# A change to a kernel

A Trainium2 kernel in Tile for eight cores. Each change is traced through the code before it is run; then its result is given, and at the end why.

## The inputs

From the reference program:

~~~python
kernel_name = 'mk_flamingo_gated_d1_seqx_r4_cf50c5'
~~~

The reference program's inputs, by name, type and shape, before any split over the cores:

~~~text
x: bfloat16 [8, 256, 512]
ctx_2048: bfloat16 [8, 256, 512]
g_xattn: bfloat16 [1]
g_ffn: bfloat16 [1]
L0_xattn_Wq: bfloat16 [512, 512]
L0_xattn_Wk: bfloat16 [128, 512]
L0_xattn_Wv: bfloat16 [128, 512]
L0_xattn_Wfc: bfloat16 [512, 512]
L0_xattn_bfc: bfloat16 [512]
L0_ffn_router_weight: bfloat16 [8, 512]
L0_ffn_sh_gate: bfloat16 [2048, 512]
L0_ffn_sh_up: bfloat16 [2048, 512]
L0_ffn_sh_down: bfloat16 [512, 2048]
L0_ffn_r_gate: bfloat16 [256, 512]
L0_ffn_r_up: bfloat16 [256, 512]
L0_ffn_r_down: bfloat16 [512, 256]
~~~

## The kernel

This version passes the check below. Lines that stand in the diff are not repeated here, as marked.

~~~python
from concourse import mybir
# ... lines 2 to 11 stand in the diff
        "ctx_2048": (ALL, None, None),
        "L0_xattn_Wfc": (ALL, None),
        "L0_ffn_sh_gate": (ALL, None),
        "L0_ffn_sh_up": (ALL, None),
        "L0_ffn_sh_down": (None, ALL),
        "L0_ffn_r_gate": (ALL, None),
        "L0_ffn_r_up": (ALL, None),
        "L0_ffn_r_down": (ALL, None),
    }
def kernel(tc, ins, outs):
# ... lines 22 to 27 stand in the diff
        ps = ctx.enter_context(tc.psum_pool(name="ps", bufs=1))
# ... lines 29 to 43 stand in the diff
        u_sb = T([128, 2, 512], BF, "u_sb")
        d_sb = T([128, 4, 256], BF, "d_sb")
        rg_sb = T([32, 512], BF, "rg_sb")
        ru_sb = T([32, 512], BF, "ru_sb")
        rd_sb = T([64, 256], BF, "rd_sb")
# ... lines 49 to 198 stand in the diff
            nc.gpsimd.tensor_copy(rgp[:, q].rearrange("p c (r n) -> p r c n", r=4), rgw[:, 4 * q:4 * q + 4])
# ... lines 200 to 268 stand in the diff
            nc.vector.tensor_scalar(nt[:], top[:, 0:1], -1.0, None, op0=OP.mult)
# ... lines 270 to 321 stand in the diff
~~~

## The check

Each version is built for the chip and then run in the instruction-level simulator with its race detector on. The run must end, and the outputs must be finite and agree with the reference within bounds. A version can fail by a data race, a semaphore race, a deadlock, NaN or inf, wrong values, a read of memory that it has not written, or a refusal by the build. The simulator fills memory that was never written with NaN and refuses most reads of bytes that still belong to an earlier tile. Tile gives a tile its slot at its first write; tiles of one tag take their slots in the order in which the code first writes them, while other ready work may be reordered; a deadlock over slots is found when the kernel is built. The race detector takes semaphore waits and drains, with what follows from them, as order. Queue order serves between TensorE's matmuls and transposes, except in the row-tile case below; on another engine it does not order a compute instruction's write after an earlier compute instruction's read, whatever the distance. It also counts as data races, when nothing orders them, two engines on one PSUM bank and 32-partition quadrant, reads included; two matmuls from different row tiles of one tiling mode into one bank and quadrant; and two Pool instructions in which different Q7 cores both read or both write the same 16 partitions, the cores being counted from each operand's start partition. A wait on an engine's compute instruction covers its earlier compute instructions. Most reads of SBUF or PSUM bytes last written under another tensor's name are refused, padding included.

## Change 1, to the kernel above

~~~diff
--- before.py
+++ after.py
@@ -2,10 +2,13 @@
 from concourse.masks import make_identity
 BF = mybir.dt.bfloat16
 F32 = mybir.dt.float32
+I32 = mybir.dt.int32
 AF = mybir.ActivationFunctionType
 OP = mybir.AluOpType
 AX = mybir.AxisListType
 ALL = ("core_a", "core_b", "hbm")
+SHIFT = 0.3
+S_LO, S_HI = 1e-30, 1e30
 def input_shard_spec():
     return {
         "x": (ALL, None, None),
@@ -22,6 +25,7 @@
     nc = tc.nc
     out = outs[0]
     from contextlib import ExitStack
+    PE, ACT, DVE = mybir.EngineType.PE, mybir.EngineType.Activation, mybir.EngineType.DVE
     with ExitStack() as ctx:
         cst = ctx.enter_context(tc.sbuf_pool(name="cst", bufs=1))
         wk = ctx.enter_context(tc.sbuf_pool(name="wk", bufs=2))
@@ -29,15 +33,17 @@
         def T(shape, dt, name):
             return cst.tile(shape, dt, name=name)
         def bank(tag, shape, dt=F32, bufs=1):
-            return ps.tile(shape, dt, name=tag, tag=tag, bufs=bufs)
-        S = lambda: bank("s", [128, 2, 512], bufs=2)
-        M = lambda shape, dt=F32: bank("m", shape, dt, bufs=1)
-        GU = lambda shape, dt=F32: bank("gu", shape, dt, bufs=2)
-        DN = lambda shape, dt=F32: bank("dn", shape, dt, bufs=1)
+            return ps.tile(list(shape), dt, name=tag, tag=tag, bufs=bufs)
+        SC = lambda shape=(128, 2, 512), dt=F32: bank("sc", shape, dt, bufs=2)
+        GU = lambda shape=(128, 512), dt=F32: bank("gu", shape, dt, bufs=2)
+        M = lambda shape=(128, 512), dt=F32: bank("m", shape, dt)
+        DN = lambda shape=(128, 512), dt=F32: bank("dn", shape, dt)
+        cs = lambda c: slice(c * 128, (c + 1) * 128)
+        ctx.enter_context(tc.manual_schedule(engines={PE, ACT, DVE}))
+        x_sb = T([128, 2, 512], BF, "x_sb")
         ctx_sb = T([128, 2, 512], BF, "ctx_sb")
         wk_sb = T([128, 512], BF, "wk_sb")
         wv_sb = T([128, 512], BF, "wv_sb")
-        x_sb = T([128, 2, 512], BF, "x_sb")
         wq_sb = T([128, 4, 512], BF, "wq_sb")
         fc_sb = T([64, 512], BF, "fc_sb")
         g_sb = T([128, 2, 512], BF, "g_sb")
@@ -49,150 +55,221 @@
         rt_sb = T([8, 512], BF, "rt_sb")
         bfc_sb = T([128, 512], BF, "bfc_sb")
         gx_sb = T([128, 2], BF, "gx_sb")
-        nc.sync.dma_start(out=ctx_sb[:], in_=ins["ctx_2048"][0].rearrange("(t p) d -> p t d", p=128))
-        nc.scalar.dma_start(out=x_sb[:], in_=ins["x"][0].rearrange("(t p) d -> p t d", p=128))
-        nc.sync.dma_start(out=wk_sb[:], in_=ins["L0_xattn_Wk"][:, :])
-        nc.scalar.dma_start(out=wq_sb[:], in_=ins["L0_xattn_Wq"].rearrange("(b p) d -> p b d", p=128))
-        nc.sync.dma_start(out=wv_sb[:], in_=ins["L0_xattn_Wv"][:, :])
-        nc.sync.dma_start(out=g_sb[:], in_=ins["L0_ffn_sh_gate"].rearrange("(b p) d -> p b d", p=128))
-        nc.sync.dma_start(out=u_sb[:], in_=ins["L0_ffn_sh_up"].rearrange("(b p) d -> p b d", p=128))
-        nc.sync.dma_start(out=fc_sb[:], in_=ins["L0_xattn_Wfc"][:, :])
-        nc.sync.dma_start(out=rg_sb[:], in_=ins["L0_ffn_r_gate"][:, :])
-        nc.sync.dma_start(out=ru_sb[:], in_=ins["L0_ffn_r_up"][:, :])
-        nc.sync.dma_start(out=d_sb[:], in_=ins["L0_ffn_sh_down"].rearrange("(b p) d -> p b d", p=128))
-        nc.sync.dma_start(out=rd_sb[:], in_=ins["L0_ffn_r_down"][:, :])
-        nc.sync.dma_start(out=rt_sb[:], in_=ins["L0_ffn_router_weight"][:, :])
-        nc.sync.dma_start(out=bfc_sb[:], in_=ins["L0_xattn_bfc"][:].partition_broadcast(128))
-        nc.sync.dma_start(out=gx_sb[:, 0:1], in_=ins["g_xattn"][:].partition_broadcast(128))
-        nc.sync.dma_start(out=gx_sb[:, 1:2], in_=ins["g_ffn"][:].partition_broadcast(128))
+        xv = ins["x"][0].rearrange("(t p) d -> p t d", p=128)
+        wqv = ins["L0_xattn_Wq"].rearrange("(b p) d -> p b d", p=128)
+        gv = ins["L0_ffn_sh_gate"].rearrange("(b p) d -> p b d", p=128)
+        uv = ins["L0_ffn_sh_up"].rearrange("(b p) d -> p b d", p=128)
+        sp, aq = nc.sync.dma_start, nc.scalar.dma_start
+        sp(out=x_sb[:, 0], in_=xv[:, 0])
+        aq(out=wq_sb[:, 0:2], in_=wqv[:, 0:2])
+        sp(out=ctx_sb[:], in_=ins["ctx_2048"][0].rearrange("(t p) d -> p t d", p=128))
+        aq(out=wk_sb[:], in_=ins["L0_xattn_Wk"][:, :])
+        sp(out=x_sb[:, 1], in_=xv[:, 1])
+        aq(out=wq_sb[:, 2:4], in_=wqv[:, 2:4])
+        sp(out=wv_sb[:], in_=ins["L0_xattn_Wv"][:, :])
+        sp(out=fc_sb[:], in_=ins["L0_xattn_Wfc"][:, :])
+        sp(out=rg_sb[:], in_=ins["L0_ffn_r_gate"][:, :])
+        sp(out=ru_sb[:], in_=ins["L0_ffn_r_up"][:, :])
+        sp(out=g_sb[:, 0], in_=gv[:, 0])
+        sp(out=u_sb[:, 0], in_=uv[:, 0])
+        sp(out=g_sb[:, 1], in_=gv[:, 1])
+        sp(out=u_sb[:, 1], in_=uv[:, 1])
+        sp(out=d_sb[:], in_=ins["L0_ffn_sh_down"].rearrange("(b p) d -> p b d", p=128))
+        sp(out=rd_sb[:], in_=ins["L0_ffn_r_down"][:, :])
+        sp(out=rt_sb[:], in_=ins["L0_ffn_router_weight"][:, :])
+        sp(out=gx_sb[:, 0:1], in_=ins["g_xattn"][:].partition_broadcast(128))
+        sp(out=gx_sb[:, 1:2], in_=ins["g_ffn"][:].partition_broadcast(128))
+        sp(out=bfc_sb[:], in_=ins["L0_xattn_bfc"][:].partition_broadcast(128))
         ident = T([128, 128], BF, "ident")
         make_identity(nc, ident[:])
+        mhalf = T([128, 1], F32, "mhalf")
+        nc.gpsimd.memset(mhalf[:], -0.5)
+        warm = T([128, 1], F32, "warm")
+        nc.scalar.activation(warm[:], mhalf[:], AF.Exp)
         ones = T([128, 128], BF, "ones")
-        nc.vector.memset(ones[:], 1.0)
+        nc.gpsimd.memset(ones[:], 1.0)
+        va = T([128, 2, 8, 32], BF, "va")
+        nc.gpsimd.memset(va[:].bitcast(F32), 0.0)
+        fcp = T([64, 2, 4, 4, 32], BF, "fcp")
+        nc.gpsimd.memset(fcp[:].bitcast(F32), 0.0)
+        for s in range(2):
+            nc.gpsimd.tensor_copy(fcp[:, s, :, :, 0:16], fc_sb[:, s * 256:(s + 1) * 256].rearrange("p (j h d) -> p h j d", j=4, h=4))
+        ak = T([128, 1], F32, "ak")
+        nc.vector.tensor_reduce(ak[:], ident[:].rearrange("p (j e) -> p j e", e=32)[:, :, 0:16], axis=AX.XY, op=OP.add)
+        al = T([128, 1], F32, "al")
+        nc.vector.tensor_scalar(al[:], ak[:], 2.0, -1.0, op0=OP.mult, op1=OP.add)
+        nk = T([128, 1], F32, "nk")
+        nc.vector.tensor_scalar(nk[:], ak[:], SHIFT, -SHIFT, op0=OP.mult, op1=OP.add)
         wqT = T([128, 4, 2, 4, 128], BF, "wqT")
         wkT = T([128, 4, 2, 128], BF, "wkT")
         wvT = T([128, 4, 128], BF, "wvT")
-        nc.gpsimd.memset(wkT[:], 0.0)
-        nc.gpsimd.memset(wqT[:], 0.0)
-        Mp = T([128, 2, 2, 4, 128], BF, "Mp")
-        nc.gpsimd.memset(Mp[:], 0.0)
-        va = T([128, 2, 8, 17], BF, "va")
-        nc.gpsimd.memset(va[:], 1.0)
-        mhalf = T([128, 1], F32, "mhalf")
-        nc.gpsimd.memset(mhalf[:], -0.5)
-        tg = T([128, 2], F32, "tg")
-        nc.scalar.activation(tg[:], gx_sb[:], AF.Tanh)
-        tgh = T([128, 1], F32, "tgh")
-        nc.vector.tensor_scalar(tgh[:], tg[:, 1:2], 0.5, None, op0=OP.mult)
-        ctxT = T([128, 4, 256], BF, "ctxT")
-        pt = GU([128, 4, 256], BF)
-        for c in range(4):
-            for t in range(2):
-                nc.tensor.transpose(pt[:, c, t * 128:(t + 1) * 128], ctx_sb[:, t, c * 128:(c + 1) * 128], ident[:])
-        nc.vector.tensor_copy(ctxT[:], pt[:])
-        pt = GU([128, 2, 4, 128], BF)
-        for c in range(4):
-            nc.tensor.transpose(pt[:, 0, c, :], wk_sb[:, c * 128:(c + 1) * 128], ident[:])
-        for c in range(4):
-            nc.tensor.transpose(pt[:, 1, c, :], wv_sb[:, c * 128:(c + 1) * 128], ident[:])
-        nc.vector.tensor_copy(
-            wkT[:].rearrange("p c s (j e) -> p c (s j) e", e=32)[:, :, :, 0:16],
-            pt[:, 0].rearrange("p c (g d) -> p c g d", d=16),
-        )
-        nc.vector.tensor_copy(wvT[:], pt[:, 1])
-        kT = T([128, 2, 256], BF, "kT")
-        pk = S()
-        for s in range(2):
-            for c in range(4):
-                nc.tensor.matmul(pk[:, s, 0:256], wkT[:, c, s, :], ctxT[:, c, :], start=(c == 0), stop=(c == 3))
-        nc.scalar.copy(kT[:], pk[:, :, 0:256])
-        pv = M([128, 2, 128])
-        for kt in range(2):
-            for c in range(4):
-                nc.tensor.matmul(pv[:, kt, :], ctxT[:, c, kt * 128:(kt + 1) * 128], wvT[:, c, :], start=(c == 0), stop=(c == 3))
-        nc.vector.tensor_copy(va[:, :, :, 0:16], pv[:].rearrange("p k (g d) -> p k g d", d=16))
-        def layernorm(dst, src, tagp):
+        def ln_stats(src, tagp):
             st = wk.tile([128, 6], F32, name=tagp + "st")
             nc.vector.bn_stats(st[:], src)
             mv = wk.tile([128, 2], F32, name=tagp + "mv")
             nc.vector.bn_aggr(mv[:], st[:])
-            rs = wk.tile([128, 1], F32, name=tagp + "rs")
             ve = wk.tile([128, 1], F32, name=tagp + "ve")
             nc.vector.tensor_scalar(ve[:], mv[:, 1:2], 1e-5, None, op0=OP.add)
+            rs = wk.tile([128, 1], F32, name=tagp + "rs")
             nc.gpsimd.tensor_tensor(rs[:], ve[:], mhalf[:], op=OP.pow)
+            return mv, rs
+        def ln_apply(dst, src, mv, rs):
             nc.vector.tensor_scalar(dst, src, mv[:, 0:1], rs[:], op0=OP.subtract, op1=OP.mult)
+        ctxT = T([128, 4, 256], BF, "ctxT")
         xn = T([128, 2, 512], BF, "xn")
-        for t in range(2):
-            layernorm(xn[:, t, :], x_sb[:, t, :], "l1")
-        xnT = T([128, 4, 256], BF, "xnT")
-        pt = GU([128, 4, 256], BF)
-        for c in range(4):
-            for t in range(2):
-                nc.tensor.transpose(pt[:, c, t * 128:(t + 1) * 128], xn[:, t, c * 128:(c + 1) * 128], ident[:])
-        nc.vector.tensor_copy(xnT[:], pt[:])
-        for b in range(4):
-            pt = GU([128, 4, 128], BF)
-            for c in range(4):
-                nc.tensor.transpose(pt[:, c, :], wq_sb[:, b, c * 128:(c + 1) * 128], ident[:])
+        xnT = T([128, 2, 4, 128], BF, "xnT")
+        kT = T([128, 2, 256], BF, "kT")
+        qT = T([128, 2, 2, 512], BF, "qT")
+        def wq_block(b, pt):
+            for c in range(4):
+                nc.tensor.transpose(pt[:, c, :], wq_sb[:, b, cs(c)], ident[:])
             for jj in range(2):
                 g = 2 * b + jj
                 s, j = g // 4, g % 4
-                nc.scalar.copy(
-                    wqT[:, :, s, :, 32 * j:32 * j + 16],
-                    pt[:, :, 64 * jj:64 * jj + 64].rearrange("p c (h d) -> p c h d", d=16),
-                )
-        qT = T([128, 2, 4, 256], BF, "qT")
-        for s in range(2):
-            for hp in range(2):
-                pq = S()
-                for i in range(2):
-                    hh = 2 * hp + i
-                    for c in range(4):
-                        nc.tensor.matmul(pq[:, i, 0:256], wqT[:, c, s, hh, :], xnT[:, c, :], start=(c == 0), stop=(c == 3))
-                nc.scalar.mul(qT[:, s, 2 * hp:2 * hp + 2, :], pq[:, :, 0:256], 0.25)
-        p1 = T([128, 1536], BF, "p1")
-        p2 = T([128, 1152], BF, "p2")
-        p3 = T([128, 1024], BF, "p3")
-        a1 = T([128, 8, 1536], BF, "a1")
-        a2 = T([128, 8, 1152], BF, "a2")
-        a3 = T([128, 8, 1024], BF, "a3")
+                for rep, cp in enumerate((nc.vector.tensor_copy, nc.scalar.copy)):
+                    o = 32 * j + 16 * rep
+                    cp(wqT[:, :, s, :, o:o + 16], pt[:, :, 64 * jj:64 * jj + 64].rearrange("p c (h d) -> p c h d", d=16))
+        def xn_T(t, pt, cp):
+            for c in range(4):
+                nc.tensor.transpose(pt[:, c, :], xn[:, t, cs(c)], ident[:])
+            cp(xnT[:, t], pt[:])
+        def q_proj(s, t, pq):
+            for hh in range(4):
+                for c in range(4):
+                    nc.tensor.matmul(pq[:, cs(hh)], wqT[:, c, s, hh, :], xnT[:, t, c, :], start=(c == 0), stop=(c == 3))
+            nc.scalar.activation(qT[:, s, t, :], pq[:], AF.Prelu, scale=0.25, alpha=al[:])
+        def k_proj(s, pk):
+            for c in range(4):
+                nc.tensor.matmul(pk[:], wkT[:, c, s, :], ctxT[:, c, :], start=(c == 0), stop=(c == 3))
+            km = wk.tile([128, 1], F32, name="km")
+            nc.vector.tensor_reduce(km[:], pk[:], axis=AX.X, op=OP.max, apply_absolute_value=True)
+            kb = wk.tile([128, 1], F32, name="kb")
+            nc.vector.tensor_tensor(kb[:], km[:], nk[:], op=OP.mult)
+            nc.vector.tensor_scalar(kT[:, s, :], pk[:], ak[:], kb[:], op0=OP.mult, op1=OP.add)
+        ln0 = ln_stats(x_sb[:, 0, :], "l1")
+        wq_block(0, GU((128, 4, 128), BF))
+        wq_block(1, GU((128, 4, 128), BF))
+        ln_apply(xn[:, 0, :], x_sb[:, 0, :], *ln0)
+        xn_T(0, M((128, 4, 128), BF), nc.vector.tensor_copy)
+        pt = SC((128, 4, 256), BF)
+        for c in range(4):
+            for t in range(2):
+                nc.tensor.transpose(pt[:, c, cs(t)], ctx_sb[:, t, cs(c)], ident[:])
+        nc.vector.tensor_copy(ctxT[:], pt[:])
+        pt = SC((128, 4, 128), BF)
+        for c in range(4):
+            nc.tensor.transpose(pt[:, c, :], wk_sb[:, cs(c)], ident[:])
+        wkv = wkT[:].rearrange("p c s (j e) -> p (c s j) e", e=32)
+        nc.vector.tensor_copy(wkv[:, :, 0:16], pt[:].rearrange("p c (g d) -> p (c g) d", d=16))
+        nc.scalar.copy(wkv[:, :, 16:32], pt[:].rearrange("p c (g d) -> p (c g) d", d=16))
+        q_proj(0, 0, DN())
+        k_proj(0, M((128, 256)))
+        ln1 = ln_stats(x_sb[:, 1, :], "l1")
+        ln_apply(xn[:, 1, :], x_sb[:, 1, :], *ln1)
+        P = [[T([128, 2, 4, 4, 128], BF, f"P{t}{s}") for s in range(2)] for t in range(2)]
+        oT = [[T([128, 4, 128], BF, f"oT{t}{s}") for s in range(2)] for t in range(2)]
+        den = T([128, 2, 4], F32, "den")
+        def p2_tile(t, s, k, mT=None):
+            kt, jp = k // 2, k % 2
+            sc = SC()
+            for i in range(2):
+                j = 2 * jp + i
+                r = slice(32 * j, 32 * j + 32)
+                nc.tensor.matmul(sc[:, i, :], kT[r, s, cs(kt)], qT[r, s, t, :], start=True, stop=(mT is None))
+                if mT is not None:
+                    nc.tensor.matmul(sc[:, i, :], ones[r, :], mT[r], start=False, stop=True)
+            nc.scalar.activation(P[t][s][:, kt, 2 * jp:2 * jp + 2].rearrange("p j h q -> p (j h q)"),
+                                 sc[:].rearrange("p i n -> p (i n)"), AF.Exp)
+        avst = {}
+        def av_mm(t, s, kt):
+            if kt == 0:
+                avst[t, s] = DN(), M()
+            od, ov = avst[t, s]
+            for o, w in ((od, lambda g: ones[:, 0:32]), (ov, lambda g: va[:, kt, g, :])):
+                for j in range(4):
+                    nc.tensor.matmul(o[32 * j:32 * j + 32, :], w(4 * s + j), P[t][s][:, kt, j].rearrange("p h q -> p (h q)"),
+                                     start=(kt == 0), stop=(kt == 1))
+        def av_norm(t, s, check=True):
+            od, ov = avst[t, s]
+            rc = wk.tile([128, 512], F32, name="rc")
+            nc.vector.reciprocal(rc[:], od[:])
+            nc.vector.tensor_tensor(oT[t][s][:].rearrange("p h q -> p (h q)"), ov[:], rc[:], op=OP.mult)
+            if check:
+                u = 2 * t + s
+                nc.vector.tensor_reduce(den[:, 0, u:u + 1], rc[:], axis=AX.X, op=OP.max)
+                nc.vector.tensor_reduce(den[:, 1, u:u + 1], rc[:], axis=AX.X, op=OP.min)
+        pA = T([128, 768], BF, "pA")
+        pB = T([128, 1024], BF, "pB")
+        pC = T([128, 1024], BF, "pC")
+        pD = T([128, 1152], BF, "pD")
+        aA = T([128, 8, 768], BF, "aA")
+        aB = T([128, 8, 1024], BF, "aB")
+        aC = T([128, 8, 1024], BF, "aC")
+        aD = T([128, 8, 1152], BF, "aD")
         rtT = T([128, 4, 8], BF, "rtT")
-        def tr_block(dst, srcs, n, eng):
-            pt = GU([128, len(srcs), n], BF)
+        def tr(dst, srcs, n, pool=None):
+            pt = (pool or GU)([128, n * len(srcs)], BF)
             for i, sap in enumerate(srcs):
-                nc.tensor.transpose(pt[:, i, :], sap, ident[0:sap.shape[0], 0:sap.shape[0]])
-            if eng == "v":
-                nc.vector.tensor_copy(dst, pt[:])
-            else:
-                nc.scalar.copy(dst, pt[:])
-        cs = lambda c: slice(c * 128, (c + 1) * 128)
-        tr_block(p1[:, 0:256].rearrange("p (c n) -> p c n", c=4), [fc_sb[:, cs(c)] for c in range(4)], 64, "a")
-        tr_block(p1[:, 256:768].rearrange("p (c n) -> p c n", c=4), [g_sb[:, 0, cs(c)] for c in range(4)], 128, "v")
-        tr_block(p1[:, 768:1280].rearrange("p (c n) -> p c n", c=4), [u_sb[:, 0, cs(c)] for c in range(4)], 128, "a")
-        tr_block(p1[:, 1280:1408].rearrange("p (c n) -> p c n", c=4), [rg_sb[:, cs(c)] for c in range(4)], 32, "v")
-        tr_block(p1[:, 1408:1536].rearrange("p (c n) -> p c n", c=4), [ru_sb[:, cs(c)] for c in range(4)], 32, "v")
-        tr_block(p2[:, 0:512].rearrange("p (c n) -> p c n", c=4), [g_sb[:, 1, cs(c)] for c in range(4)], 128, "v")
-        tr_block(p2[:, 512:1024].rearrange("p (c n) -> p c n", c=4), [u_sb[:, 1, cs(c)] for c in range(4)], 128, "a")
-        tr_block(p2[:, 1024:1152].rearrange("p (c n) -> p c n", c=2), [rd_sb[:, cs(c)] for c in range(2)], 64, "a")
-        for b in range(2):
-            tr_block(p3[:, b * 512:(b + 1) * 512].rearrange("p (c n) -> p c n", c=4),
-                     [d_sb[:, o, cs(b)] for o in range(4)], 128, "va"[b])
-        tr_block(rtT[:], [rt_sb[:, cs(c)] for c in range(4)], 8, "v")
-        with tc.collective(replica_groups=[list(range(8))], shared_outs=[a1[:], a2[:], a3[:]], sems=3) as cc:
-            for sem, a, p in zip(cc.sems, (a1, a2, a3), (p1, p2, p3)):
-                inc = cc.remote_dma_broadcast_einops(a[:], p[:], remote_sem=sem, repeat="R p f -> S p R f")
-                cc.wait_inc(sem, inc, acquire=[a[:]])
+                nc.tensor.transpose(pt[:, i * n:(i + 1) * n], sap, ident[0:sap.shape[0], 0:sap.shape[0]])
+            nc.vector.tensor_copy(dst, pt[:])
+        def send(a, p):
+            with tc.collective(replica_groups=[list(range(8))], shared_outs=[a[:]], sems=1) as cc:
+                inc = cc.remote_dma_broadcast_einops(a[:], p[:], remote_sem=cc.sems[0], repeat="R p f -> S p R f")
+                cc.wait_inc(cc.sems[0], inc, acquire=[a[:]])
+        fcv = lambda s, hh: fcp[:, s, hh].rearrange("p j e -> p (j e)")
+        p2_tile(0, 0, 0)
+        p2_tile(0, 0, 1)
+        tr(pA[:, 0:512], [fcv(s, hh) for s in range(2) for hh in range(4)], 64)
+        tr(pA[:, 512:768], [rg_sb[:, cs(c)] for c in range(4)] + [ru_sb[:, cs(c)] for c in range(4)], 32)
+        p2_tile(0, 0, 2)
+        tr(pB[:], [g_sb[:, 0, cs(c)] for c in range(4)] + [u_sb[:, 0, cs(c)] for c in range(4)], 128)
+        p2_tile(0, 0, 3)
+        wq_block(2, GU((128, 4, 128), BF))
+        wq_block(3, GU((128, 4, 128), BF))
+        q_proj(1, 0, DN())
+        k_proj(1, M((128, 256)))
+        p2_tile(0, 1, 0)
+        pt = GU([128, 4, 128], BF)
+        for c in range(4):
+            nc.tensor.transpose(pt[:, c, :], wv_sb[:, cs(c)], ident[:])
+        nc.vector.tensor_copy(wvT[:], pt[:])
+        pv = GU([128, 2, 128])
+        for kt in range(2):
+            for c in range(4):
+                nc.tensor.matmul(pv[:, kt, :], ctxT[:, c, cs(kt)], wvT[:, c, :], start=(c == 0), stop=(c == 3))
+        nc.vector.tensor_copy(va[:, :, :, 0:16], pv[:].rearrange("p k (g d) -> p k g d", d=16))
+        p2_tile(0, 1, 1)
+        av_mm(0, 0, 0)
+        av_mm(0, 0, 1)
+        p2_tile(0, 1, 2)
+        av_norm(0, 0)
+        tr(pC[:], [g_sb[:, 1, cs(c)] for c in range(4)] + [u_sb[:, 1, cs(c)] for c in range(4)], 128)
+        p2_tile(0, 1, 3)
+        xn_T(1, GU((128, 4, 128), BF), nc.vector.tensor_copy)
+        q_proj(0, 1, GU())
+        tr(pD[:, 0:1024], [d_sb[:, o, cs(b)] for b in range(2) for o in range(4)], 128)
+        tr(pD[:, 1024:1152], [rd_sb[:, cs(c)] for c in range(2)], 64)
+        tr(rtT[:].rearrange("p c n -> p (c n)"), [rt_sb[:, cs(c)] for c in range(4)], 8)
+        send(aA, pA)
+        send(aB, pB)
+        send(aC, pC)
+        send(aD, pD)
+        tg = T([128, 2], F32, "tg")
+        tgh = T([128, 1], F32, "tgh")
         bt = T([128, 512], F32, "bt")
         xb = T([128, 2, 512], F32, "xb")
+        nc.scalar.activation(tg[:], gx_sb[:], AF.Tanh)
+        nc.gpsimd.tensor_scalar(tgh[:], tg[:, 1:2], 0.5, None, op0=OP.mult)
         nc.gpsimd.tensor_scalar(bt[:], bfc_sb[:], tg[:, 0:1], None, op0=OP.mult)
         for t in range(2):
             nc.gpsimd.tensor_tensor(xb[:, t, :], x_sb[:, t, :], bt[:], op=OP.add)
-        fcw = a1[:, :, 0:256].rearrange("p r (c n) -> p r c n", c=4)
-        gw = [a1[:, :, 256:768].rearrange("p r (c n) -> p r c n", c=4), a2[:, :, 0:512].rearrange("p r (c n) -> p r c n", c=4)]
-        uw = [a1[:, :, 768:1280].rearrange("p r (c n) -> p r c n", c=4), a2[:, :, 512:1024].rearrange("p r (c n) -> p r c n", c=4)]
-        rgw = a1[:, :, 1280:1408].rearrange("p r (c n) -> p r c n", c=4)
-        ruw = a1[:, :, 1408:1536].rearrange("p r (c n) -> p r c n", c=4)
-        rdw = a2[:, :, 1024:1152].rearrange("p r (c n) -> p r c n", c=2)
+        cv = lambda a, o, c, n: a[:, :, o:o + c * n].rearrange("p r (c n) -> p r c n", c=c)
+        fcw = cv(aA, 0, 8, 64)
+        rgw, ruw = cv(aA, 512, 4, 32), cv(aA, 640, 4, 32)
+        gw = [cv(aB, 0, 4, 128), cv(aC, 0, 4, 128)]
+        uw = [cv(aB, 512, 4, 128), cv(aC, 512, 4, 128)]
+        dw = aD[:, :, 0:1024]
+        rdw = cv(aD, 1024, 2, 64)
         rgp = T([128, 2, 4, 128], BF, "rgp")
         rup = T([128, 2, 4, 128], BF, "rup")
         for q in range(2):
@@ -200,69 +277,31 @@
             nc.gpsimd.tensor_copy(rup[:, q].rearrange("p c (r n) -> p r c n", r=4), ruw[:, 4 * q:4 * q + 4])
         x1 = T([128, 2, 512], F32, "x1")
         xn2T = T([128, 2, 4, 128], BF, "xn2T")
-        def attention(t):
-            at = wk.tile([128, 512], BF, name="at")
-            for s in range(2):
-                for hp in range(2):
-                    for jp in range(2):
-                        sc = S()
-                        for jj in range(2):
-                            j = 2 * jp + jj
-                            for i in range(2):
-                                hh = 2 * hp + i
-                                nc.tensor.matmul(
-                                    sc[:, jj, i * 256:(i + 1) * 256],
-                                    qT[32 * j:32 * j + 32, s, hh, t * 128:(t + 1) * 128],
-                                    kT[32 * j:32 * j + 32, s, :], start=True, stop=True)
-                        nc.vector.tensor_reduce(
-                            Mp[:, t, s, 2 * hp:2 * hp + 2, :].rearrange("p h (j e) -> p j h e", e=32)[:, 2 * jp:2 * jp + 2, :, 0],
-                            sc[:].rearrange("p j (h k) -> p j h k", h=2), axis=AX.X, op=OP.max, negate=True)
-                pm = M([128, 4, 128], BF)
-                for hh in range(4):
-                    nc.tensor.transpose(pm[:, hh, :], Mp[:, t, s, hh, :], ident[:])
-                mT = wk.tile([128, 4, 128], BF, name="mT")
-                nc.scalar.copy(mT[:], pm[:])
-                P = wk.tile([128, 2, 4, 4, 128], BF, name="P")
-                for kt in range(2):
-                    for jp in range(2):
-                        sc = S()
-                        for jj in range(2):
-                            j = 2 * jp + jj
-                            r = slice(32 * j, 32 * j + 32)
-                            nc.tensor.matmul(sc[:, jj, :], kT[r, s, kt * 128:(kt + 1) * 128],
-                                             qT[r, s, :, t * 128:(t + 1) * 128], start=True, stop=False)
-                            nc.tensor.matmul(sc[:, jj, :], ones[r, :], mT[r], start=False, stop=True)
-                        nc.scalar.activation(P[:, kt, 2 * jp:2 * jp + 2].rearrange("p j h q -> p j (h q)"), sc[:], AF.Exp)
-                po = M([128, 16, 17])
-                for j in range(4):
-                    for hh in range(4):
-                        for kt in range(2):
-                            nc.tensor.matmul(po[:, 4 * j + hh, :], P[:, kt, j, hh, :], va[:, kt, 4 * s + j, :],
-                                             start=(kt == 0), stop=(kt == 1))
-                rc = wk.tile([128, 16, 1], F32, name="rc")
-                nc.vector.reciprocal(rc[:], po[:, :, 16:17])
-                nc.vector.tensor_tensor(at[:, s * 256:(s + 1) * 256].rearrange("p (h d) -> p h d", d=16),
-                                        po[:, :, 0:16], rc[:].broadcast_to([128, 16, 16]), op=OP.mult)
-            pa = M([128, 4, 128], BF)
-            for c in range(4):
-                nc.tensor.transpose(pa[:, c, :], at[:, cs(c)], ident[:])
-            aT = wk.tile([128, 4, 128], BF, name="aT")
-            nc.vector.tensor_copy(aT[:], pa[:])
-            pf = M([128, 8, 64])
-            for c in range(4):
-                nc.tensor.matmul(pf[:], aT[:, c, :], fcw[:, :, c, :], start=(c == 0), stop=(c == 3))
+        chst = {}
+        def fc_mm(t, s, pool):
+            if s == 0:
+                chst[t] = pool((128, 8, 64))
+            pf = chst[t]
+            for hh in range(4):
+                nc.tensor.matmul(pf[:], oT[t][s][:, hh, :], fcw[:, :, 4 * s + hh, :], start=(s == hh == 0), stop=(s == 1 and hh == 3))
+        def chain(t, pool):
+            pf = chst[t]
             nc.vector.scalar_tensor_tensor(x1[:, t, :], pf[:].rearrange("p r n -> p (r n)"), tg[:, 0:1], xb[:, t, :], op0=OP.mult, op1=OP.add)
+            ln = ln_stats(x1[:, t, :], "l2")
             xn2 = wk.tile([128, 512], BF, name="xn2")
-            layernorm(xn2[:], x1[:, t, :], "l2")
-            pa = M([128, 4, 128], BF)
+            ln_apply(xn2[:], x1[:, t, :], *ln)
+            pa = pool([128, 4, 128], BF)
             for c in range(4):
                 nc.tensor.transpose(pa[:, c, :], xn2[:, cs(c)], ident[:])
             nc.vector.tensor_copy(xn2T[:, t], pa[:])
-        def ffn(t):
-            rhs = [xn2T[:, t, c, :] for c in range(4)]
+        ys = [T([128, 8, 512], BF, f"ys{t}") for t in range(2)]
+        hs = [[T([128, 2, 128], BF, f"h{t}{k}") for k in range(9)] for t in range(2)]
+        cw = [T([128, 1], F32, f"cw{t}") for t in range(2)]
+        rhs = lambda t, c: xn2T[:, t, c, :]
+        def router(t):
             pl = M([128, 8])
             for c in range(4):
-                nc.tensor.matmul(pl[:], rhs[c], rtT[:, c, :], start=(c == 0), stop=(c == 3))
+                nc.tensor.matmul(pl[:], rhs(t, c), rtT[:, c, :], start=(c == 0), stop=(c == 3))
             top = wk.tile([128, 8], F32, name="top")
             nc.vector.max(top[:], pl[:])
             nt = wk.tile([128, 1], F32, name="nt")
@@ -270,52 +309,138 @@
             e2 = wk.tile([128, 2], F32, name="e2")
             sm = wk.tile([128, 1], F32, name="sm")
             nc.scalar.activation(e2[:], top[:, 0:2], AF.Exp, bias=nt[:], accum_out=sm[:])
-            rs = wk.tile([128, 1], F32, name="rsm")
-            nc.vector.reciprocal(rs[:], sm[:])
-            w2 = wk.tile([128, 2], F32, name="w2")
-            nc.vector.tensor_scalar(w2[:], e2[:], rs[:], None, op0=OP.mult)
-            cw = wk.tile([128, 1], F32, name="cw")
-            nc.vector.tensor_reduce(cw[:], w2[:], axis=AX.X, op=OP.add)
-            nc.vector.tensor_tensor(cw[:], cw[:], tgh[:], op=OP.mult)
-            def gu(wg, wu):
-                pg = GU([128, 4, 128])
-                for k, w in enumerate(wg + wu):
-                    for c in range(4):
-                        nc.tensor.matmul(pg[:, k, :], w(c), rhs[c], start=(c == 0), stop=(c == 3))
-                th = wk.tile([128, 2, 128], F32, name="th", bufs=3)
-                nc.scalar.activation(th[:], pg[:, 0:2, :], AF.Tanh, scale=0.5)
-                a = wk.tile([128, 2, 128], F32, name="sa", bufs=3)
-                nc.vector.scalar_tensor_tensor(a[:], th[:], 1.0, pg[:, 0:2, :], op0=OP.add, op1=OP.mult)
-                h = wk.tile([128, 2, 128], BF, name="h", bufs=10)
-                nc.vector.tensor_tensor(h[:], a[:], pg[:, 2:4, :], op=OP.mult)
-                return h
-            hr = gu([lambda c, q=q: rgp[:, q, c, :] for q in range(2)],
-                    [lambda c, q=q: rup[:, q, c, :] for q in range(2)])
-            pd = DN([128, 8, 64])
+            def rest():
+                rs = wk.tile([128, 1], F32, name="rsm")
+                nc.vector.reciprocal(rs[:], sm[:])
+                w2 = wk.tile([128, 2], F32, name="w2")
+                nc.vector.tensor_scalar(w2[:], e2[:], rs[:], None, op0=OP.mult)
+                nc.vector.tensor_reduce(cw[t][:], w2[:], axis=AX.X, op=OP.add)
+                nc.vector.tensor_tensor(cw[t][:], cw[t][:], tgh[:], op=OP.mult)
+            return rest
+        def gu(t, k, pg):
+            if k == 0:
+                ws = [lambda c, w=w, q=q: w[:, q, c, :] for w in (rgp, rup) for q in range(2)]
+            else:
+                b, rp = (k - 1) // 4, (k - 1) % 4
+                ws = [lambda c, w=w[b], r=2 * rp + i: w[:, r, c, :] for w in (gw, uw) for i in range(2)]
+            for n, w in enumerate(ws):
+                for c in range(4):
+                    nc.tensor.matmul(pg[:, n, :], w(c), rhs(t, c), start=(c == 0), stop=(c == 3))
+            th = wk.tile([128, 2, 128], F32, name="th", bufs=3)
+            nc.scalar.activation(th[:], pg[:, 0:2, :], AF.Tanh, scale=0.5)
+            a = wk.tile([128, 2, 128], F32, name="sa", bufs=3)
+            nc.vector.scalar_tensor_tensor(a[:], th[:], 1.0, pg[:, 0:2, :], op0=OP.add, op1=OP.mult)
+            nc.vector.tensor_tensor(hs[t][k][:], a[:], pg[:, 2:4, :], op=OP.mult)
+        x1r = [T([128, 512], F32, f"x1r{t}") for t in range(2)]
+        def dn_r(t, pd):
             for q in range(2):
-                nc.tensor.matmul(pd[:], hr[:, q, :], rdw[:, :, q, :], start=(q == 0), stop=(q == 1))
-            x1r = wk.tile([128, 512], F32, name="x1r")
-            nc.vector.scalar_tensor_tensor(x1r[:], pd[:].rearrange("p r n -> p (r n)"), cw[:], x1[:, t, :], op0=OP.mult, op1=OP.add)
-            hs = []
-            for b in range(2):
-                for rp in range(4):
-                    hs.append((b, rp, gu([lambda c, r=2 * rp + i: gw[b][:, r, c, :] for i in range(2)],
-                                         [lambda c, r=2 * rp + i: uw[b][:, r, c, :] for i in range(2)])))
-            pd = DN([128, 512])
-            n = 0
-            for b, rp, h in hs:
-                for i in range(2):
-                    nc.tensor.matmul(pd[:], h[:, i, :], a3[:, 2 * rp + i, b * 512:(b + 1) * 512], start=(n == 0), stop=(n == 15))
-                    n += 1
+                nc.tensor.matmul(pd[:], hs[t][0][:, q, :], rdw[:, :, q, :], start=(q == 0), stop=(q == 1))
+            nc.vector.scalar_tensor_tensor(x1r[t][:], pd[:].rearrange("p r n -> p (r n)"), cw[t][:], x1[:, t, :], op0=OP.mult, op1=OP.add)
+        def dn_s(t, k, pd):
+            b, rp = (k - 1) // 4, (k - 1) % 4
+            for i in range(2):
+                nc.tensor.matmul(pd[:], hs[t][k][:, i, :], dw[:, 2 * rp + i, b * 512:(b + 1) * 512],
+                                 start=(k == 1 and i == 0), stop=(k == 8 and i == 1))
+        def end(t, pd):
             y = T([128, 512], BF, f"y{t}")
-            nc.vector.scalar_tensor_tensor(y[:], pd[:], tgh[:], x1r[:], op0=OP.mult, op1=OP.add)
-            return y
-        attention(0)
-        attention(1)
-        ys = [T([128, 8, 512], BF, f"ys{t}") for t in range(2)]
-        for t in range(2):
-            y = ffn(t)
-            with tc.collective(replica_groups=[list(range(8))], shared_outs=[ys[t][:]], sems=1) as cc:
-                inc = cc.remote_dma_broadcast_einops(ys[t][:], y[:], remote_sem=cc.sems[0], repeat="R p f -> S p R f")
-                cc.wait_inc(cc.sems[0], inc, acquire=[ys[t][:]])
+            nc.vector.scalar_tensor_tensor(y[:], pd[:], tgh[:], x1r[t][:], op0=OP.mult, op1=OP.add)
+            send(ys[t], y)
             nc.sync.dma_start(out=out[:, t * 128:(t + 1) * 128, :].rearrange("r p d -> p r d"), in_=ys[t][:])
+        G4 = (128, 4, 128)
+        av_mm(0, 1, 0)
+        av_mm(0, 1, 1)
+        p2_tile(1, 0, 0)
+        av_norm(0, 1)
+        q_proj(1, 1, GU())
+        p2_tile(1, 0, 1)
+        fc_mm(0, 0, GU)
+        fc_mm(0, 1, GU)
+        p2_tile(1, 0, 2)
+        p2_tile(1, 0, 3)
+        chain(0, M)
+        av_mm(1, 0, 0)
+        p2_tile(1, 1, 0)
+        av_mm(1, 0, 1)
+        av_norm(1, 0)
+        gu(0, 0, GU(G4))
+        p2_tile(1, 1, 1)
+        gu(0, 1, GU(G4))
+        p2_tile(1, 1, 2)
+        gu(0, 2, GU(G4))
+        p2_tile(1, 1, 3)
+        gu(0, 3, GU(G4))
+        av_mm(1, 1, 0)
+        av_mm(1, 1, 1)
+        av_norm(1, 1)
+        mm = T([128, 2], F32, "mm")
+        nc.vector.tensor_reduce(mm[:, 0:1], den[:, 0, :], axis=AX.X, op=OP.max)
+        nc.vector.tensor_reduce(mm[:, 1:2], den[:, 1, :], axis=AX.X, op=OP.min)
+        b0 = T([128, 1], F32, "b0")
+        nc.vector.tensor_scalar(b0[:], mm[:, 0:1], 1.0 / S_LO, None, op0=OP.is_gt)
+        bad = T([128, 1], BF, "bad")
+        nc.vector.scalar_tensor_tensor(bad[:], mm[:, 1:2], 1.0 / S_HI, b0[:], op0=OP.is_lt, op1=OP.add)
+        gu(0, 4, GU(G4))
+        pb = M([1, 1])
+        nc.tensor.matmul(pb[:], bad[:], ones[:, 0:1], start=True, stop=True)
+        flag = T([1, 1], I32, "flag")
+        nc.vector.tensor_copy(flag[:], pb[:])
+        for k in range(5, 9):
+            gu(0, k, GU(G4))
+        fv = nc.values_load(flag[0:1, 0:1], min_val=0, max_val=256)
+        with tc.If(fv > 0):
+            Mp = T([128, 4, 128], BF, "Mp")
+            nc.vector.memset(Mp[:].bitcast(F32), 0.0)
+            mTs = T([128, 4, 128], BF, "mTs")
+            for t in range(2):
+                for s in range(2):
+                    for j in range(4):
+                        r = slice(32 * j, 32 * j + 32)
+                        sc = SC((128, 4, 256))
+                        for hh in range(4):
+                            nc.tensor.matmul(sc[:, hh, :], qT[r, s, t, cs(hh)], kT[r, s, :], start=True, stop=True)
+                        mx = wk.tile([128, 4], F32, name="mx")
+                        nc.vector.tensor_reduce(mx[:], sc[:], axis=AX.X, op=OP.max, negate=True)
+                        nc.vector.tensor_copy(Mp[:, :, 32 * j], mx[:])
+                        nc.vector.tensor_tensor(Mp[:, :, 32 * j + 1], mx[:], Mp[:, :, 32 * j], op=OP.subtract)
+                    pm = M([128, 4, 128], BF)
+                    for hh in range(4):
+                        nc.tensor.transpose(pm[:, hh, :], Mp[:, hh, :], ident[:])
+                    nc.vector.tensor_copy(mTs[:], pm[:])
+                    for k in range(4):
+                        p2_tile(t, s, k, mTs)
+                    av_mm(t, s, 0)
+                    av_mm(t, s, 1)
+                    av_norm(t, s, check=False)
+            fc_mm(0, 0, GU)
+            fc_mm(0, 1, GU)
+            chain(0, M)
+            for k in range(9):
+                gu(0, k, GU(G4))
+        rest0 = router(0)
+        fc_mm(1, 0, M)
+        fc_mm(1, 1, M)
+        rest0()
+        dn_r(0, GU((128, 8, 64)))
+        pd = DN()
+        for k in range(1, 5):
+            dn_s(0, k, pd)
+        chain(1, M)
+        for k in range(5, 9):
+            dn_s(0, k, pd)
+        end(0, pd)
+        rest1 = router(1)
+        pg2 = None
+        seq = []
+        pd1 = [None]
+        for k in range(9):
+            gu(1, k, (GU if k % 2 == 0 else SC)(G4))
+            if k == 1:
+                rest1()
+            if k == 2:
+                dn_r(1, M((128, 8, 64)))
+                pd1 = DN()
+            if k >= 3:
+                dn_s(1, k - 2, pd1)
+        dn_s(1, 7, pd1)
+        dn_s(1, 8, pd1)
+        end(1, pd1)
~~~

### Trace

1. Hunks in order.
- Constants: `I32`, `SHIFT`, `S_LO`, `S_HI`.
- Engine names `PE, ACT, DVE`, then `tc.manual_schedule(engines={PE, ACT, DVE})`.
- PSUM tags: `sc` (2 bufs), `gu` (2), `m` (1), `dn` (1).
- Loads: split and spread over two queues.
- Constants in SBUF: `va` widened to 32, new `fcp`, `ak`, `al`, `nk`, `warm`.
- Projections: `wqT`, `wkT` and `kT` hold each head twice; Prelu and a shift replace the max.
- Attention: `P{t}{s}`, `oT{t}{s}`, `den`; denominators through `ones`.
- Sends: `pA..pD`, `aA..aD`, four collectives with one semaphore each.
- FFN: split into `router`, `gu`, `dn_r`, `dn_s`, `end`; `hs` becomes 18 named tiles.
- Fallback: `flag`, `values_load`, `tc.If(fv > 0)` with `Mp`, `mTs`.

2. PSUM space. `SC` holds `[128, 2, 512]` F32, 4096 bytes, two banks, times 2 bufs = 4 banks. `GU` is at most 2048 bytes, 2 banks; `M` is 1 and `DN` is 1. The largest `tr` is `n * len(srcs)` = 1024 BF = 2048 bytes, one bank. The total is 8 of 8.

3. Does the order of one-slot tags make a cycle? `av_mm(0, 0, 0)` takes `DN` and `M`; before `av_norm(0, 0)` only `p2_tile(0, 1, 2)` intervenes, on `sc`. `av_mm(0, 1, ...)` is followed by `p2_tile(1, 0, 0)` and `av_norm(0, 1)`. `chain(0, M)` comes before `av_mm(1, 0, 0)`. In the tail, `pl` is read by `nc.vector.max` before `fc_mm(1, 0, M)`, and `chain(1, M)` reads `pf` before its `pa`. `pd` ends in `end(0, pd)` before `pd1 = DN()`. `fc_mm(0, 0, GU)` holds one `gu` slot until `chain(0, M)`, with no `GU` call between. No cycle.

4. Do row tiles share a bank? `p2_tile` writes `sc[:, i, :]` from rows `32*j`, j = 2*jp+i; i = 0 and i = 1 are separate 2 KiB banks. The second matmul with `ones[r, :]` uses the same rows. In the fallback all four `hh` of one j use the same `r`, and j+1 takes the other slot. A slot's reuse waits for ACT or DVE to have read it. `av_mm` writes column tiles `o[32 * j:32 * j + 32, :]` with K=128, one quadrant each. The PSUM page allows different column tiles in one bank.

5. Two engines on one bank: `wq_block` has DVE and ACT both read `pt`, and so does the `wkv` pair. Tile orders same-bank accesses of two engines within a tensor. In `gu`, ACT reads `pg` and DVE waits for `th`. No race appears.

6. Arithmetic of the shift. `ak` is 1 where p mod 32 < 16, otherwise 0; `al` is 1 or -1, `nk` is 0 or -0.3. So `qT` holds 0.25q and |0.25q|, and `kT` holds k and -0.3·max|k|. The extra term is one constant per query and head, which softmax cancels. The fallback's `Mp[:, :, 32 * j]` and `+ 1` hold a high and a low part, summed by `ones[r, :]`. `alpha=al[:]` is a per-partition operand; the Trainium skill says Prelu takes the instruction's alpha, but does not plainly say that the builder accepts a pointer there. The range of the scores rests on inputs that are not printed.

7. Indices. `fcp[:, s, hh]` is 4·32 = 128 columns, giving 64 columns of `pA` each: 8·64 = 512. `rg` and `ru` fill 512 to 768. `pD` stores b·512 + o·128, and `dn_s` reads `b * 512:(b + 1) * 512`. `rdw` starts at 1024. These agree. `va` columns 16 to 31 are zero, so `oT` has zero rows there and no unwritten bytes are read. `Mp` is cleared before its transposes.

8. Does SBUF still hold everything? Every `T` name is a slot of its own in `cst`, and `wk` has 2 or 3 bufs per name. Bytes per partition:
- Inputs: x 2048, ctx 2048, wk 1024, wv 1024, wq 4096, fc 1024, g 2048, u 2048, d 2048, rg 1024, ru 1024, rd 512, rt 1024, bfc 1024 = 22016.
- `ident` 256, `ones` 256, `va` 1024, `fcp` 2048, `wqT` 8192, `wkT` 2048, `wvT` 1024, `ctxT` 2048, `xn` 2048, `xnT` 2048, `kT` 1024, `qT` 4096 = 26112. Running total 48128.
- `P{t}{s}`: 2·4·4·128·2 = 8192, four of them, 32768; `oT` 4·1024 = 4096. Running total 84992.
- `pA..pD`: 1536+2048+2048+2304 = 7936. `aA..aD` are eight times that, 63488. Running total 156416.
- `bt` 2048, `xb` 4096, `rgp` 2048, `rup` 2048, `x1` 4096, `xn2T` 2048 = 16384. Running total 172800.
- `ys` 16384, `hs` 18·512 = 9216, `x1r` 4096, `y0`/`y1` 2048. Running total 204544.
- `Mp` 1024 and `mTs` 1024: 206592.
- `wk`: `rc` 2·2048, `xn2` 2·1024, `th` 3·1024, `sa` 3·1024 = 12288. Total 218880, before small tiles such as `den`, `rtT`, `top` and their padding.

9. The limit: the SBUF page gives 224 KiB per partition less 16 KiB of DMA-descriptor scratch, about 208 KiB = 212992 bytes. The sum is 5888 bytes above it, and small tiles only add. Could slots be shared? Tags differ for each `T` name, and `bufs=1` gives each its own space; `P00` and `aA` are never released to one another. As a cross-check, the earlier code's `cst` and `wk` come to roughly 187 KiB, which fits; the growth is `P` from 16 to 32 KiB, four more KiB of `a*`, and `oT`, `rc`, `hs` and others. The overflow stands unless the scratch is not withheld; 224 KiB would hold it.

10. Remaining places. The sends use distinct buffers, each written only by its collective. `values_load` is bounded by `max_val=256`, matching 128 rows of at most 2. Every tile read after the `If` was also written before it. Nothing there fails earlier than the build.

11. Weighing. Dataflow, banks and slot order close. The one count that disagrees is SBUF: about 214 KiB of named slots against about 208 KiB usable, met when the pools are placed, before any simulation. The forecast is a refusal by the build for space; the remaining doubt is whether the allocator really withholds the scratch.

Verdict before the run: the build refuses it (chance of passing: 42 in 100).

### Result

The version was refused by the build.

~~~text
ValueError: Not enough space for pool "wk" with 13.0625 kb per partition, max_allocated=0 in MemoryType.SB. There was 5.5625 kb per partition left
Pool allocated at kernel.py:38
~~~

## Trying a fix

Steps 8 and 9 found this. The message gives `wk` 13.0625 KiB against 5.5625 left, so 7.5 KiB are missing. Writing the result over `x1` saves 4 KiB; one slot each for `rc` and `sa`, both used by DVE alone, saves 2 and 2.

~~~diff
--- before.py
+++ after.py
@@ -192,5 +192,5 @@
         def av_norm(t, s, check=True):
             od, ov = avst[t, s]
-            rc = wk.tile([128, 512], F32, name="rc")
+            rc = wk.tile([128, 512], F32, name="rc", bufs=1)
             nc.vector.reciprocal(rc[:], od[:])
             nc.vector.tensor_tensor(oT[t][s][:].rearrange("p h q -> p (h q)"), ov[:], rc[:], op=OP.mult)
@@ -329,12 +329,11 @@
             th = wk.tile([128, 2, 128], F32, name="th", bufs=3)
             nc.scalar.activation(th[:], pg[:, 0:2, :], AF.Tanh, scale=0.5)
-            a = wk.tile([128, 2, 128], F32, name="sa", bufs=3)
+            a = wk.tile([128, 2, 128], F32, name="sa", bufs=1)
             nc.vector.scalar_tensor_tensor(a[:], th[:], 1.0, pg[:, 0:2, :], op0=OP.add, op1=OP.mult)
             nc.vector.tensor_tensor(hs[t][k][:], a[:], pg[:, 2:4, :], op=OP.mult)
-        x1r = [T([128, 512], F32, f"x1r{t}") for t in range(2)]
         def dn_r(t, pd):
             for q in range(2):
                 nc.tensor.matmul(pd[:], hs[t][0][:, q, :], rdw[:, :, q, :], start=(q == 0), stop=(q == 1))
-            nc.vector.scalar_tensor_tensor(x1r[t][:], pd[:].rearrange("p r n -> p (r n)"), cw[t][:], x1[:, t, :], op0=OP.mult, op1=OP.add)
+            nc.vector.scalar_tensor_tensor(x1[:, t, :], pd[:].rearrange("p r n -> p (r n)"), cw[t][:], x1[:, t, :], op0=OP.mult, op1=OP.add)
         def dn_s(t, k, pd):
             b, rp = (k - 1) // 4, (k - 1) % 4
@@ -344,5 +343,5 @@
         def end(t, pd):
             y = T([128, 512], BF, f"y{t}")
-            nc.vector.scalar_tensor_tensor(y[:], pd[:], tgh[:], x1r[t][:], op0=OP.mult, op1=OP.add)
+            nc.vector.scalar_tensor_tensor(y[:], pd[:], tgh[:], x1[:, t, :], op0=OP.mult, op1=OP.add)
             send(ys[t], y)
             nc.sync.dma_start(out=out[:, t * 128:(t + 1) * 128, :].rearrange("r p d -> p r d"), in_=ys[t][:])
~~~

`wk` falls to 9.0625 KiB and 9.5625 are left, so the pools fit by 0.5 KiB. `chain(t)` has read `x1` before `dn_r(t)` overwrites it, and only `end(t)` reads it later, all on DVE. Single slots of `rc` and `sa` add no wait between engines and no cycle. What remains is a fault that the refusal hid, in the manual order, the `tc.If` or the values. Chance of passing: 75 in 100.

The patched version stopped with an error in the simulator.

~~~text
concourse.bass_interp.WorkerFailure: Worker process crashed during simulation: 1 (exit code 1), 2 (exit code 1), 3 (exit code 1), 4 (exit code 1), 5 (exit code 1), 6 (exit code 1), 7 (exit code 1), 8 (exit code 1)
Worker 1 raised NotImplementedError: the simulator doesn't model ACTIVATE function Prelu
(The other workers' errors are in this exception's `raised`, and on stderr.)
~~~

### A second try, on top of the first

The run shows that the first fault is gone: the pools fit, and a second fault that the refusal hid now shows. Worker 1 reports that the simulator does not model `Prelu`; all eight workers crashed, the other errors being left out. The only use is in `q_proj`, which wants 0.25q where `al` is 1 and |0.25q| where `al` is -1. Both equal max(x, al·x) with x = 0.25q. The repair must give this without `Prelu`, without two PSUM inputs in one DVE instruction, and with only 0.5 KiB of SBUF left. So `nc.scalar.mul` scales `pq` into `qT`, and DVE then takes the maximum in place. Negating a bfloat16 value is exact, so no rounding is added. `Exp` and `Tanh` stood in the kernel that passed.

~~~diff
--- before.py
+++ after.py
@@ -138,5 +138,6 @@
                 for c in range(4):
                     nc.tensor.matmul(pq[:, cs(hh)], wqT[:, c, s, hh, :], xnT[:, t, c, :], start=(c == 0), stop=(c == 3))
-            nc.scalar.activation(qT[:, s, t, :], pq[:], AF.Prelu, scale=0.25, alpha=al[:])
+            nc.scalar.mul(qT[:, s, t, :], pq[:], 0.25)
+            nc.vector.scalar_tensor_tensor(qT[:, s, t, :], qT[:, s, t, :], al[:], qT[:, s, t, :], op0=OP.mult, op1=OP.max)
         def k_proj(s, pk):
             for c in range(4):
~~~

Both instructions are of kinds the kernel already uses, and no tile is added, so the space still fits. Inputs and output of the DVE instruction name the same bytes in the same order, and the matmuls on `qT` come later in the code and wait for it. The added DVE step follows program order and closes no cycle. The remaining doubts are the values under the shift, `values_load` with `tc.If`, and a race not seen so far. Chance of passing: 72 in 100.

The patched version passed the check.

The run confirms that the pools fit and that the check passes; the patched version was not run on a chip. The patch cures the shortage for the check, and the `Prelu` fault too: ACT scales and DVE takes max(x, al·x). It gives up separate `x1r` storage, the second `rc` slot, two `sa` slots and the single-instruction `Prelu`. Against the second forecast, "kinds the kernel already uses", `nc.scalar.mul` stood only in the kernel before change 1.

## Why change 1 failed

The size comes from the SBUF skill page: usable SBUF is 224 KiB per partition less the scratch. Each name in the `bufs=1` pool `cst`, which stays open for the whole kernel, has a slot of its own. Before the change `P` rotated through two slots of one name in `wk`, 16 KiB in all; the four `P{t}{s}` names in `cst` take 32 KiB.

The second rule comes from the first try's run: a version can pass the check only if the simulator models every activation function that the run executes, whatever the builder accepts. The kernel before the change was protected because it scaled `qT` with `nc.scalar.mul` and had no `Prelu`.

On a chip. The build refuses this version, so no program exists and nothing reaches a chip.

The trace in hindsight. The forecast was right, and steps 8 and 9 decided it. The small tiles that step 8 left out add 544 bytes in `cst`, 15 names at 32 bytes and `rtT` at 64, and 1088 bytes in `wk`, 17 small names with two 32-byte slots each. With step 9's excess that makes 7520 of the 7680 bytes missing; the printed tiles do not account for the other 160. The earlier kernel's "roughly 187 KiB" is about 188 KiB with its small tiles.

Two remarks of the trace are false and did not matter here. Step 1 says that `kT` holds each head twice, but its second copy is replaced by the shift, as step 6 has it. Step 10 says that every tile read after the `If` was also written before it, but `cw` and the `hs` tiles of t = 1 are first written after it, and before they are read.

The result settles step 9's doubt: the scratch is withheld. Step 6 asked whether the builder accepts `alpha=al[:]`. The first try still held that line and reached the simulator, so the build let it through. What stopped it was the function itself, which the trace did not foresee. The values that `Prelu` gives with a pointer there stay untested. The range of the scores, also left open in step 6, is within what the check asks, since the patched version passed it.

To carry over. When a change adds SBUF tiles, or turns rotating tiles into separately named `bufs=1` tiles, add up every SBUF name in bytes per partition against about 208 KiB, padded small tiles included. When it brings in a new activation function, ask also whether the simulator models it.
